# A change to a kernel

A Trainium2 kernel in Tile for eight cores. Each change is traced through the code before it is run; then its result is given, and at the end why.

## The inputs

From the reference program:

~~~python
kernel_name = 'mk_adj_ffn_d1_adj_r2_b4f3a0'
_drawn_inputs = setup_float32
def setup_float32(seed: int=0):
    np.random.seed(seed)
    _w = jnp.asarray
    def _rec_inputs():
        import jax
        import jax.numpy as jnp
        _gk = jax.random.key(0)
        x = -0.0002928 + 1 * jax.random.normal(jax.random.fold_in(_gk, 1), (3327, 256), jnp.float32)
        _a = jax.random.bernoulli(jax.random.fold_in(_gk, 2), 0.00480914, (3327, 3327))
        _af = _a.astype(jnp.float32)
        adj = _af
        return (x, adj)
    x, adj = _rec_inputs()
    def _L0_gnn_setup():
        import jax, jax.numpy as jnp
        import numpy as np
        N = 4096
        D_IN = 256
        HEADS = 8
        DPH = 256 // HEADS
        EDGE_P = 0.01
        key = jax.random.key(0)
        k1, k2, k3 = jax.random.split(key, 3)
        H = jax.random.normal(k1, (N, D_IN), dtype=jnp.float32)
        adj = (jax.random.uniform(k2, (N, N)) < EDGE_P).astype(jnp.float32)
        limit = float(np.sqrt(6.0 / (D_IN + DPH)))
        W = jax.random.uniform(k3, (HEADS, D_IN, DPH), jnp.float32, -limit, limit)
        b = jnp.zeros((HEADS, DPH), jnp.float32)
        return {'H': H, 'adj': adj, 'W': W, 'b': b}
    _L0_gnn_all = _L0_gnn_setup()
    _L0_gnn_in = {k: v for k, v in _L0_gnn_all.items() if k in ('W', 'b')}
    del _L0_gnn_all
    def _L0_ffn_setup():
        import jax, jax.numpy as jnp
        import numpy as np
        B, S, D, H, E = (4, 512, 256, 1024, 8)
        key = jax.random.key(0)
        ks = jax.random.split(key, 7)
        scale = 1.0 / np.sqrt(D)
        return {'x': jax.random.normal(ks[0], (B, S, D), dtype=jnp.float32), 'Wg': jax.random.normal(ks[1], (D, E), dtype=jnp.float32) * scale, 'bg': jnp.zeros((E,), dtype=jnp.float32), 'W1': jax.random.normal(ks[2], (E, D, H), dtype=jnp.float32) * scale, 'b1': jnp.zeros((E, H), dtype=jnp.float32), 'W2': jax.random.normal(ks[3], (E, H, D), dtype=jnp.float32) * (1.0 / np.sqrt(H)), 'b2': jnp.zeros((E, D), dtype=jnp.float32)}
    _L0_ffn_all = _L0_ffn_setup()
    _L0_ffn_in = {k: v for k, v in _L0_ffn_all.items() if k in ('Wg', 'bg', 'W1', 'b1', 'W2', 'b2')}
    del _L0_ffn_all
    return {'x': x, 'adj': adj, 'L0_gnn_W': _L0_gnn_in['W'], 'L0_gnn_b': _L0_gnn_in['b'], 'L0_ffn_Wg': _L0_ffn_in['Wg'], 'L0_ffn_bg': _L0_ffn_in['bg'], 'L0_ffn_W1': _L0_ffn_in['W1'], 'L0_ffn_b1': _L0_ffn_in['b1'], 'L0_ffn_W2': _L0_ffn_in['W2'], 'L0_ffn_b2': _L0_ffn_in['b2']}
def setup_float32(seed=0):
    import zlib
    import numpy as np
    out = dict(_drawn_inputs(seed))
    spreads = {'L0_gnn_b': (0.0, 0.403),
     'L0_ffn_bg': (0.0, 0.721),
     'L0_ffn_b1': (0.0, 0.8),
     'L0_ffn_b2': (0.0, 0.8)}
    factors = {}
    for name, (base, spread) in spreads.items():
        noise = np.random.default_rng([zlib.crc32(name.encode()), seed]).standard_normal(out[name].shape)
        drawn = base * np.exp(spread * noise) if base else spread * noise
        out[name] = jnp.asarray(drawn.astype(out[name].dtype))
    for name, factor in factors.items():
        out[name] = (out[name] * factor).astype(out[name].dtype)
    return out
def setup_inputs():
    return {k: jnp.asarray(v).astype(jnp.bfloat16) for k, v in setup_float32(0).items()}
~~~

## The kernel

This version passes the check below.

~~~python
import numpy as np
import ml_dtypes
import concourse.bass as bass
import concourse.tile as tile
from concourse import mybir
from concourse.kernels.custom_comms.mesh import tile_mesh_allgather_device
F32, BF16, F16, I32 = mybir.dt.float32, mybir.dt.bfloat16, mybir.dt.float16, mybir.dt.int32
ALU = mybir.AluOpType
ACTF = mybir.ActivationFunctionType
AX = mybir.AxisListType
ET = mybir.EngineType
N, D, E, H = 3327, 256, 8, 1024
TP, NT = 104, 4
R = TP * NT
NC = 26
GROUPS = [(0, 2)] + [(c, c + 4) for c in range(2, 26, 4)]
CAP = 64
NOV = 6
NB = E + NOV
NQ = NB // 2
SLOTS = NB * CAP
FAR = 4096.0
EPS = 1e-5
def row_start(r):
    return r * (N - R) // 7
def input_shard_spec():
    return {}
def _consts():
    c = np.zeros((128, 128 + TP + 128 + 128 + 32), np.float32)
    c[:, :128] = np.eye(128)
    k, m = np.meshgrid(np.arange(TP), np.arange(TP), indexing="ij")
    c[:TP, 128:128 + TP] = (k < m)
    c[:, 128 + TP:256 + TP] = 1.0
    c[:, 256 + TP:384 + TP] = 1.0 / D
    c[:, 384 + TP:] = np.tile(CAP * np.arange(E), NT)
    h = np.zeros((128, SLOTS + TP), np.float16)
    h[:, :SLOTS] = np.arange(SLOTS)
    h[:TP, SLOTS:] = np.eye(TP)
    w8 = np.tile(8.0 - np.arange(E), NT)
    jr = np.repeat(np.arange(NOV), E)
    thr = np.tile(np.arange(1, NOV + 1) * CAP, E)
    ex = np.tile(np.arange(E), NOV)
    k64 = CAP * np.arange(E) - (FAR + CAP * (E - 1))
    f = np.concatenate([w8, jr, thr, ex, np.ones(E), k64])
    f = np.broadcast_to(f, (128, f.size))
    f = np.concatenate([f, np.arange(128)[:, None] + 128 * np.arange(NQ)[None, :]], axis=1)
    return c.astype(ml_dtypes.bfloat16), h, np.ascontiguousarray(f.astype(np.float32))
def kernel(tc, ins, outs):
    nc = tc.nc
    V, S, G, PE = nc.vector, nc.scalar, nc.gpsimd, nc.tensor
    out = outs[0]
    x, adj = ins["x"], ins["adj"]
    cb, ch, cf = _consts()
    cb_d = nc.inline_tensor(cb, name="cb")
    ch_d = nc.inline_tensor(ch, name="ch")
    cf_d = nc.inline_tensor(cf, name="cf")
    pid = nc.sync.partition_id()
    start = nc.sync.snap((pid * (N - R)) // 7, min_val=0, max_val=N - R)
    with (
        tc.sbuf_pool(name="const", bufs=1) as cp,
        tc.sbuf_pool(name="big", bufs=1) as bp,
        tc.sbuf_pool(name="work", bufs=3) as wp,
        tc.psum_pool(name="pp", bufs=1) as pp,
        tc.manual_schedule(),
    ):
        S.preload_act_table_set("natural_log_exp_and_others")
        cbf = cp.tile([128, cb.shape[1]], BF16, name="cbf")
        ident = cbf[:, 0:128]
        tri = cbf[0:TP, 128:128 + TP]
        ones = cbf[:, 128 + TP:256 + TP]
        onesd = cbf[:, 256 + TP:384 + TP]
        e64row = cbf[0:1, 384 + TP:416 + TP]
        xr = bp.tile([128, NC, D], BF16, name="xr")
        at = bp.tile([128, NC, R], BF16, name="at")
        def load_x(g):
            c0, c1 = GROUPS[g]
            lo, hi = c0 * 128, min(c1 * 128, N)
            full = (hi - lo) // 128
            nc.sync.dma_start(xr[:, c0:c0 + full, :],
                              x[lo:lo + full * 128, :].rearrange("(c p) d -> p c d", p=128))
            if lo + full * 128 < hi:
                nc.sync.dma_start(xr[:, c1 - 1, :], x[N - 128:N, :])
        def load_adj(g):
            c0, c1 = GROUPS[g]
            lo, hi = c0 * 128, min(c1 * 128, N)
            if hi - lo < (c1 - c0) * 128:
                nc.sync.dma_start_transpose(at[:, c0:c1 - 1, :], adj[bass.ds(start, R), lo:lo + (c1 - 1 - c0) * 128])
                nc.sync.dma_start_transpose(at[:, c1 - 1:c1, :], adj[bass.ds(start, R), N - 128:N])
            else:
                nc.sync.dma_start_transpose(at[:, c0:c1, :], adj[bass.ds(start, R), lo:hi])
        xl = bp.tile([TP, NT, D], BF16, name="xl")
        gw = cp.tile([128, 2, 8, 32], BF16, name="gw")
        gwf = [gw[:, k, :, :].rearrange("p h e -> p (h e)") for k in range(2)]
        br = cp.tile([82, 128], BF16, name="br")
        wg = cp.tile([128, 2, E], BF16, name="wg")
        gb = cp.tile([1, 2, D], BF16, name="gb")
        bg = cp.tile([TP, E], BF16, name="bg")
        cfs = cp.tile([128, cf.shape[1]], F32, name="cfs")
        chs = cp.tile([128, ch.shape[1]], F16, name="chs")
        G.dma_start(br[0:64, :], ins["L0_ffn_b1"][:, :].rearrange("e (c p) -> (e c) p", p=128))
        G.dma_start(br[64:80, :], ins["L0_ffn_b2"][:, :].rearrange("e (c p) -> (e c) p", p=128))
        G.dma_start(br[80:82, :], ins["L0_gnn_b"][:, :].rearrange("h e -> (h e)").rearrange("(c p) -> c p", p=128))
        G.dma_start(wg[:], ins["L0_ffn_Wg"][:, :].rearrange("(k p) e -> p k e", p=128))
        G.dma_start(gb[:], ins["L0_gnn_b"][:, :].rearrange("h e -> (h e)").unsqueeze(0).unsqueeze(0)
                    .broadcast_to([1, 2, D]))
        G.dma_start(bg[:], ins["L0_ffn_bg"][:].unsqueeze(0).broadcast_to([TP, E]))
        load_x(0)
        load_x(1)
        load_adj(0)
        nc.sync.dma_start(cbf[:], cb_d[:, :])
        for k in range(2):
            nc.sync.dma_start(gw[:, k, :, :],
                              ins["L0_gnn_W"][:, k * 128:(k + 1) * 128, :].rearrange("h p e -> p h e"))
        load_x(2)
        load_adj(1)
        nc.sync.dma_start(xl[:], x[bass.ds(start, R), :].rearrange("(t p) d -> p t d", t=NT))
        load_x(3)
        load_adj(2)
        load_x(4)
        load_adj(3)
        load_x(5)
        load_adj(4)
        load_x(6)
        load_adj(5)
        load_adj(6)
        nc.sync.dma_start(cfs[:], cf_d[:, :])
        nc.sync.dma_start(chs[:], ch_d[:, :])
        iota = chs[:, 0:SLOTS]
        ident16 = chs[0:TP, SLOTS:SLOTS + TP]
        w8v = cfs[0:TP, 0:32].rearrange("p (t e) -> p t e", e=E)
        jrs = cfs[:, 32:80].rearrange("p (j e) -> p j e", e=E)
        thrs = cfs[:, 80:128].rearrange("p (e i) -> p e i", i=NOV)
        exs = cfs[:, 128:176].rearrange("p (j e) -> p j e", e=E)
        on8 = cfs[:, 176:184]
        k64 = cfs[0:TP, 184:192]
        iop = cfs[:, 192:192 + NQ]
        w1 = bp.tile([128, E, 2, H], BF16, name="w1")
        w2 = bp.tile([128, E, 8, D], BF16, name="w2")
        for e in range(E):
            nc.sync.dma_start(w1[:, e, :, :], ins["L0_ffn_W1"][e].rearrange("(k p) h -> p k h", p=128))
            nc.sync.dma_start(w2[:, e, :, :], ins["L0_ffn_W2"][e].rearrange("(c p) d -> p c d", p=128))
        wov1 = bp.tile([128, 4, 2, H], BF16, name="wov1")
        wov2 = bp.tile([128, 4, 8, D], BF16, name="wov2")
        xn = bp.tile([128, NC, D], BF16, name="xn")
        zt = bp.tile([128, 2, R], BF16, name="zt")
        epst = cp.tile([128, 1], F32, name="epst")
        G.memset(epst[:], EPS)
        warm = cp.tile([128, 512], BF16, name="warm")
        V.memset(warm[:], 0.0)
        zrow = warm[0:1, 0:32]
        x2 = [pp.tile([TP, 2, D], F32, name=f"x2{i}") for i in range(2)]
        def misc(shape, dtype, name):
            return pp.tile(shape, dtype, name=name, tag="misc")
        wps = misc([128, 512], F32, "wps")
        for _ in range(15):
            PE.matmul(wps[:], lhsT=warm[:, 0:128], rhs=warm[:], start=True, stop=True)
        def rstd_of(var, n, p, tag):
            r = wp.tile([p, n], F32, name="rstd", tag=tag)
            S.activation(r[:], var, ACTF.Ln, bias=epst[0:p, :])
            S.activation(r[:], r[:], ACTF.Exp, scale=-0.5)
            return r
        NE = "AAGAAVGAAAGAA"
        def stats(g):
            c0, c1 = GROUPS[g]
            n = c1 - c0
            st = wp.tile([128, n, 6], F32, name="st", tag="st")
            mv = wp.tile([128, n, 2], F32, name="mv", tag="mv")
            for i in range(n):
                V.bn_stats(st[:, i, :], xr[:, c0 + i, :])
            for i in range(n):
                V.bn_aggr(mv[:, i, :], st[:, i, :])
            rstd = rstd_of(mv[:, :, 1], n, 128, "rstd")
            nmr = wp.tile([128, n], F32, name="nmr", tag="nmr")
            V.scalar_tensor_tensor(nmr[:], mv[:, :, 0], -1.0, rstd[:], op0=ALU.mult, op1=ALU.mult)
            return mv, rstd, nmr
        def norm(g, sts):
            mv, rstd, nmr = sts
            c0, c1 = GROUPS[g]
            for c in range(c0, c1):
                i = c - c0
                m = NE[c % 13]
                if m == "A":
                    S.activation(xn[:, c, :], xr[:, c, :], ACTF.Identity,
                                 bias=nmr[:, i:i + 1], scale=rstd[:, i:i + 1])
                else:
                    (V if m == "V" else G).tensor_scalar(
                        xn[:, c, :], xr[:, c, :], mv[:, i, 0:1], rstd[:, i:i + 1],
                        op0=ALU.subtract, op1=ALU.mult)
                if c == NC - 1:
                    V.memset(xn[0:1, c, :], 0.0)
        nbc = cp.tile([128, E, 10], F32, name="nbc")
        gbc = cp.tile([128, 2], F32, name="gbc")
        xlt = bp.tile([128, 2, R], BF16, name="xlt")
        wgh = cp.tile([128, 2, 2, E], BF16, name="wgh")
        gh = cp.tile([128, 2, 2, E], BF16, name="gh")
        with (
            tc.psum_pool(name="ptr", bufs=2) as ptr,
            tc.psum_pool(name="pz", bufs=1) as pz,
        ):
            zps = [pz.tile([128, R], F32, name=f"zps{k}") for k in range(2)]
            def mac(c):
                for k in range(2):
                    PE.matmul(zps[k][:], lhsT=xn[:, c, k * 128:(k + 1) * 128], rhs=at[:, c, :],
                              start=(c == 0), stop=(c == NC - 1))
            def split(dst, src):
                V.tensor_copy(dst[:, 0, :, :], src)
                V.tensor_tensor(dst[:, 1, :, :], src, dst[:, 0, :, :], op=ALU.subtract)
            pr = {}
            def prep_a():
                pr["cm"] = misc([128, 128], BF16, "cmpb")
                PE.transpose(pr["cm"][:, 0:82], br[:], ident[0:82, 0:82])
                pr["wtp"] = ptr.tile([128, 2, D], BF16, name="wtp", tag="tr")
                for a in range(2):
                    for k in range(2):
                        PE.transpose(pr["wtp"][:, a, k * 128:(k + 1) * 128], gwf[k][:, a * 128:(a + 1) * 128], ident)
            def prep_b():
                pb = pr["cm"]
                V.tensor_scalar(nbc[:, :, 0:8], pb[:, 0:64].rearrange("p (e c) -> p e c", c=8),
                                -1.0, None, op0=ALU.mult)
                V.tensor_scalar(nbc[:, :, 8:10], pb[:, 64:80].rearrange("p (e c) -> p e c", c=2),
                                -1.0, None, op0=ALU.mult)
                V.tensor_copy(gbc[:], pb[:, 80:82])
                pr["wt"] = cp.tile([128, 2, D], BF16, name="wt")
                S.copy(pr["wt"][:], pr["wtp"][:])
            def prep_c():
                pr["cm"] = misc([128, E], F32, "cm")
                for k in range(2):
                    PE.matmul(pr["cm"][:], lhsT=onesd, rhs=wg[:, k, :], start=(k == 0), stop=(k == 1))
                pr["xl"] = ptr.tile([128, 2, R], BF16, name="xltp", tag="tr")
                for k in range(2):
                    for t in range(NT):
                        PE.transpose(pr["xl"][:, k, t * TP:(t + 1) * TP], xl[:, t, k * 128:(k + 1) * 128],
                                     ident[0:TP, 0:TP])
            def prep_d():
                wgc = cp.tile([128, 2, E], F32, name="wgc")
                V.tensor_tensor(wgc[:], wg[:], pr["cm"][:].unsqueeze(1).broadcast_to([128, 2, E]), op=ALU.subtract)
                split(wgh, wgc[:])
                for k in range(2):
                    S.activation(xlt[:, k, :], pr["xl"][:, k, :], ACTF.Identity, bias=gbc[:, k:k + 1])
            def prep_e():
                gp = misc([128, 2, E], F32, "gp")
                wt = pr["wt"]
                for k in range(2):
                    for a in range(2):
                        for h in range(2):
                            PE.matmul(gp[:, k, :], lhsT=wt[:, a, k * 128:(k + 1) * 128], rhs=wgh[:, h, a, :],
                                      start=(a == 0 and h == 0), stop=(a == 1 and h == 1))
                pr["gp"] = gp
            def prep_f():
                gs = cp.tile([128, 2, E], F32, name="gs")
                V.tensor_copy(gs[:], pr["gp"][:])
                split(gh, gs[:])
            def prep_x2():
                for i in range(2):
                    PE.matmul(x2[i][:].rearrange("p t d -> p (t d)"), lhsT=ones[0:1, 0:TP],
                              rhs=gb[:].rearrange("p t d -> p (t d)"), start=True, stop=False)
                    for u in range(2):
                        PE.matmul(x2[i][:, u, :], lhsT=ident[0:TP, 0:TP], rhs=xl[:, 2 * i + u, :],
                                  start=False, stop=False)
            def prep_lg():
                lg = misc([TP, NT, E], F32, "lg")
                PE.matmul(lg[:].rearrange("p t e -> p (t e)"), lhsT=ones[0:1, 0:TP], rhs=zrow,
                          start=True, stop=False)
                for t in range(NT):
                    for k in range(2):
                        for h in range(2):
                            PE.matmul(lg[:, t, :], lhsT=xlt[:, k, t * TP:(t + 1) * TP], rhs=wgh[:, h, k, :],
                                      start=False, stop=False)
                return lg
            sts = {}
            NG = len(GROUPS)
            for g in range(NG + 1):
                if g < NG:
                    sts[g] = stats(g)
                if g >= 1:
                    norm(g - 1, sts.pop(g - 1))
                if g == 3:
                    prep_b()
                if g == 4:
                    prep_d()
                if g == 5:
                    prep_f()
                if g >= 1:
                    for c in range(*GROUPS[g - 1]):
                        mac(c)
                if g == 2:
                    prep_a()
                if g == 3:
                    prep_c()
                    prep_x2()
                if g == 4:
                    prep_e()
                if g == 5:
                    lg = prep_lg()
            V.tensor_copy(zt[:, 0, :], zps[0][:])
            S.copy(zt[:, 1, :], zps[1][:])
        xn2 = bp.tile([TP, NT, D], BF16, name="xn2")
        P = bp.tile([TP, NT, SLOTS], BF16, name="P")
        PT = bp.tile([128, NQ, R], BF16, name="PT")
        slB = bp.tile([128, 2, R], F16, name="slB")
        xs = bp.tile([128, NQ, 2, 128], BF16, name="xs")
        yb = bp.tile([128, NQ, D], BF16, name="yb")
        with (
            tc.psum_pool(name="ph", bufs=2) as ph,
            tc.psum_pool(name="p1", bufs=1) as p1,
        ):
            st2 = cp.tile([TP, NT, 6], F32, name="st2")
            mv2 = cp.tile([TP, NT, 2], F32, name="mv2")
            for t in range(NT):
                for k in range(2):
                    PE.matmul(x2[t // 2][:, t % 2, :], lhsT=zt[:, k, t * TP:(t + 1) * TP], rhs=gwf[k],
                              start=False, stop=(t % 2 == 1 and k == 1))
            for t in range(NT):
                for k in range(2):
                    for h in range(2):
                        PE.matmul(lg[:, t, :], lhsT=zt[:, k, t * TP:(t + 1) * TP], rhs=gh[:, h, k, :],
                                  start=False, stop=(t == NT - 1 and k == 1 and h == 1))
            def dummies(n):
                d = ph.tile([128, 512], F32, name="dmy", tag="hp")
                for _ in range(n):
                    PE.matmul(d[:], lhsT=warm[:, 0:128], rhs=warm[:], start=True, stop=True)
            dummies(12)
            for t in range(NT):
                V.bn_stats(st2[:, t, :], x2[t // 2][:, t % 2, :])
            for t in range(NT):
                V.bn_aggr(mv2[:, t, :], st2[:, t, :])
            rstd2 = rstd_of(mv2[:, :, 1], NT, TP, "rstd2")
            l = cp.tile([TP, NT, E], F32, name="l")
            V.tensor_tensor(l[:], lg[:], rstd2[:].unsqueeze(2).broadcast_to([TP, NT, E]), op=ALU.mult)
            nmr2 = cp.tile([TP, NT], F32, name="nmr2")
            V.tensor_tensor(l[:], l[:], bg[:].unsqueeze(1).broadcast_to([TP, NT, E]), op=ALU.add)
            V.scalar_tensor_tensor(nmr2[:], mv2[:, :, 0], -1.0, rstd2[:], op0=ALU.mult, op1=ALU.mult)
            mx = cp.tile([TP, NT], F32, name="mx")
            V.tensor_reduce(mx[:], l[:], axis=AX.X, op=ALU.max)
            for t in range(NT):
                S.activation(xn2[:, t, :], x2[t // 2][:, t % 2, :], ACTF.Identity,
                             bias=nmr2[:, t:t + 1], scale=rstd2[:, t:t + 1])
            def bct(a, p=TP):
                return a.unsqueeze(2).broadcast_to([p, NT, E])
            oh = cp.tile([TP, NT, E], F32, name="oh")
            ohb = cp.tile([TP, NT, E], BF16, name="ohb")
            fi = cp.tile([TP, NT], F32, name="fi")
            V.tensor_tensor(oh[:], l[:], bct(mx[:]), op=ALU.is_equal)
            V.tensor_tensor(oh[:], oh[:], w8v, op=ALU.mult)
            V.tensor_reduce(fi[:], oh[:], axis=AX.X, op=ALU.max)
            V.tensor_tensor(ohb[:], w8v, bct(fi[:]), op=ALU.is_equal)
            cnt = misc([128, 2, 32], F32, "cnt")
            rk = cnt[0:TP, 0, :].rearrange("p (t e) -> p t e", e=E)
            PE.matmul(cnt[0:TP, 0, :], lhsT=ones[0:1, 0:TP], rhs=e64row, start=True, stop=False)
            PE.matmul(cnt[0:TP, 0, :], lhsT=tri, rhs=ohb[:].rearrange("p t e -> p (t e)"), start=False, stop=False)
            for t in range(NT - 1):
                PE.matmul(rk[:, t + 1:, :], lhsT=ones[0:TP, 0:TP],
                          rhs=ohb[:, t:t + 1, :].broadcast_to([TP, NT - 1 - t, E]),
                          start=False, stop=(t == NT - 2))
            for t in range(NT):
                PE.matmul(cnt[:, 1, 0:E], lhsT=ones[0:TP, :], rhs=ohb[:, t, :], start=(t == 0), stop=(t == NT - 1))
            dummies(6)
            lim = cp.tile([TP, NT], F32, name="lim")
            V.tensor_scalar(lim[:], fi[:], -float(CAP), float(CAP * (E + 1)), op0=ALU.mult, op1=ALU.add)
            dl = cp.tile([TP, NT, E], F32, name="dl")
            V.tensor_tensor(dl[:], l[:], bct(mx[:]), op=ALU.subtract)
            S.activation(dl[:], dl[:], ACTF.Exp)
            rs = cp.tile([TP, NT, E], F32, name="rs")
            rr = cp.tile([TP, NT], F32, name="rr")
            V.tensor_tensor(rs[:], rk, ohb[:], op=ALU.mult)
            V.tensor_reduce(rr[:], rs[:], axis=AX.X, op=ALU.add)
            um = cp.tile([TP, NT], F32, name="um")
            slo = cp.tile([TP, NT], F32, name="slo")
            V.tensor_tensor(um[:], rr[:], lim[:], op=ALU.is_ge)
            V.scalar_tensor_tensor(slo[:], um[:], FAR, rr[:], op0=ALU.mult, op1=ALU.add)
            M = E * CAP
            for lo, hi in ((0, 128), (128, M)):
                for t in range(NT):
                    V.tensor_scalar(P[:, t, lo:hi], iota[0:TP, lo:hi], slo[:, t:t + 1], None, op0=ALU.is_equal)
            ge = cp.tile([128, E, NOV], F32, name="ge")
            ke = cp.tile([128, E], F32, name="ke")
            ki = cp.tile([128, E], F32, name="ki")
            kx = cp.tile([128, E], F32, name="kx")
            kb = cp.tile([TP, E], F32, name="kb")
            shi = cp.tile([TP, NT], F32, name="shi")
            sl16 = cp.tile([TP, 2, NT], F16, name="sl16")
            se = cp.tile([TP, NT], F32, name="se")
            def slot_tables():
                V.tensor_tensor(ge[:], cnt[:, 1, 0:E].unsqueeze(2).broadcast_to([128, E, NOV]), thrs, op=ALU.is_gt)
                V.tensor_reduce(se[:], dl[:], axis=AX.X, op=ALU.add)
                V.tensor_reduce(ke[:], ge[:], axis=AX.X, op=ALU.add)
                with nc.allow_low_precision(reason="score in fp16"):
                    V.reciprocal(sl16[:, 1, :], se[:])
                V.tensor_tensor_scan(ki[:], on8, ke[:], 0.0, op0=ALU.mult, op1=ALU.add)
                V.tensor_tensor(kx[:], ki[:], ke[:], op=ALU.subtract)
                V.scalar_tensor_tensor(kb[:], kx[0:TP, :], float(CAP), k64, op0=ALU.mult, op1=ALU.subtract)
                V.tensor_tensor(rs[:], ohb[:], kb[:].unsqueeze(1).broadcast_to([TP, NT, E]), op=ALU.mult)
                V.tensor_reduce(shi[:], rs[:], axis=AX.X, op=ALU.add)
                V.tensor_tensor(shi[:], shi[:], rr[:], op=ALU.add)
                V.scalar_tensor_tensor(shi[:], um[:], -FAR, shi[:], op0=ALU.mult, op1=ALU.add)
                V.tensor_tensor(sl16[:, 0, :], slo[:], shi[:], op=ALU.min)
            a0 = cp.tile([128, NOV, E], F32, name="a0")
            a1 = cp.tile([128, NOV, E], F32, name="a1")
            bov = cp.tile([128, NOV, 10], F32, name="bov")
            bpr = cp.tile([128, NOV, 10, E], F32, name="bpr")
            exf = cp.tile([1, NOV], F32, name="exf")
            exi = cp.tile([1, NOV + 1], I32, name="exi")
            def overflow_tables():
                def bj(a):
                    return a.unsqueeze(1).broadcast_to([128, NOV, E])
                V.tensor_tensor(a0[:], jrs, bj(kx[:]), op=ALU.is_ge)
                V.tensor_tensor(a1[:], jrs, bj(ki[:]), op=ALU.is_ge)
                V.tensor_tensor(a0[:], a0[:], a1[:], op=ALU.subtract)
                G.tensor_tensor(bpr[:], a0[:].unsqueeze(2).broadcast_to([128, NOV, 10, E]),
                                nbc[:].rearrange("p e c -> p c e").unsqueeze(1).broadcast_to([128, NOV, 10, E]),
                                op=ALU.mult)
                V.tensor_tensor(a1[0:1], a0[0:1], exs[0:1], op=ALU.mult)
                V.tensor_reduce(exf[:], a1[0:1], axis=AX.X, op=ALU.add)
                V.tensor_copy(exi[:, 0:NOV], exf[:])
                V.tensor_copy(exi[:, NOV:NOV + 1], ki[0:1, E - 1:E])
                V.tensor_reduce(bov[:], bpr[:], axis=AX.X, op=ALU.add)
                for t in range(NT):
                    V.tensor_scalar(P[:, t, M:], iota[0:TP, M:], shi[:, t:t + 1], None, op0=ALU.is_equal)
            def broadcast_slots():
                for j in range(2):
                    sp = misc([128, R], F32, "sp")
                    for t in range(NT):
                        PE.matmul(sp[:, t * TP:(t + 1) * TP], lhsT=sl16[:, j, t:t + 1].broadcast_to([TP, 128]),
                                  rhs=ident16, start=True, stop=True)
                    S.copy(slB[:, j, :], sp[:])
            def unsort_table(q):
                V.scalar_tensor_tensor(PT[:, q, :], slB[:, 0, :], iop[:, q:q + 1], slB[:, 1, :],
                                       op0=ALU.is_equal, op1=ALU.mult)
            def sort(q):
                xp = p1.tile([128, 2, 128], F32, name="xp", tag="xp")
                for k in range(2):
                    for t in range(NT):
                        PE.matmul(xp[:, k, :], lhsT=xn2[:, t, k * 128:(k + 1) * 128],
                                  rhs=P[:, t, q * 128:(q + 1) * 128], start=(t == 0), stop=(t == NT - 1))
                S.copy(xs[:, q, :, :], xp[:])
            hts, yss = {}, {}
            def load_overflow(j0, j1):
                _, exv = nc.values_load_multi_w_load_instructions(
                    exi[0:1, j0:j1], engines=(ET.SP,), min_val=0, max_val=E - 1)
                for j in range(j0, j1):
                    ev = exv[j - j0]
                    nc.sync.dma_start(wov1[:, j % 4, :, :], ins["L0_ffn_W1"][bass.ds(ev, 1)]
                                      .rearrange("o (k p) h -> p (o k) h", p=128))
                    nc.sync.dma_start(wov2[:, j % 4, :, :], ins["L0_ffn_W2"][bass.ds(ev, 1)]
                                      .rearrange("o (c p) d -> p (o c) d", p=128))
            def weights(b):
                if b < E:
                    return w1[:, b], w2[:, b], nbc[:, b, :]
                return wov1[:, (b - E) % 4], wov2[:, (b - E) % 4], bov[:, b - E, :]
            def ffn1(b):
                w1e, _, nb = weights(b)
                q, i = divmod(b, 2)
                hp = ph.tile([128, 8, CAP], F32, name="hp", tag="hp")
                ht = wp.tile([128, 8, CAP + 1], BF16, name="ht", tag="ht")
                hts[b] = ht
                for c in range(8):
                    for k in range(2):
                        PE.matmul(hp[:, c, :], lhsT=w1e[:, k, c * 128:(c + 1) * 128],
                                  rhs=xs[:, q, k, i * CAP:(i + 1) * CAP], start=(k == 0), stop=(k == 1))
                G.tensor_scalar(ht[:, :, CAP], nb[:, 0:8], -1.0, None, op0=ALU.mult)
                V.tensor_tensor(ht[:, :, 0:CAP], hp[:], nb[:, 0:8].unsqueeze(2).broadcast_to([128, 8, CAP]),
                                op=ALU.max)
            def ffn2(b):
                _, w2e, nb = weights(b)
                q, i = divmod(b, 2)
                ht = hts.pop(b)
                yp = (misc([128, 2, CAP + 1], F32, "yp1") if i else
                      p1.tile([128, 2, CAP + 1], F32, name="yp", tag="yp"))
                for d in range(2):
                    for c in range(8):
                        PE.matmul(yp[:, d, :], lhsT=w2e[:, c, d * 128:(d + 1) * 128], rhs=ht[:, c, :],
                                  start=(c == 0), stop=(c == 7))
                c1 = wp.tile([128, 2], F32, name="c1", tag="c1")
                V.tensor_tensor(c1[:], yp[:, :, CAP], nb[:, 8:10], op=ALU.subtract)
                if i == 0:
                    yss[q] = wp.tile([128, 2, 128], BF16, name="ysq", tag="ysq")
                for d in range(2):
                    S.activation(yss[q][:, d, i * CAP:(i + 1) * CAP], yp[:, d, 0:CAP], ACTF.Identity,
                                 bias=c1[:, d:d + 1])
            def back(q):
                ysq = yss.pop(q)
                yt = p1.tile([128, D], BF16, name="yt", tag="yt")
                for d in range(2):
                    PE.transpose(yt[:, d * 128:(d + 1) * 128], ysq[:, d, :], ident)
                S.copy(yb[:, q, :], yt[:])
            def unsort(q):
                for t in range(NT):
                    PE.matmul(x2[t // 2][:, t % 2, :], lhsT=PT[:, q, t * TP:(t + 1) * TP], rhs=yb[:, q, :],
                              start=False, stop=(q >= NQ - 2 and t % 2 == 1), skip_group_check=True)
            NB0, NQ0 = NB - 2, NQ - 1
            sort(0)
            for b in range(NB0 + 4):
                if b < NB0:
                    ffn1(b)
                    if b % 2 == 0 and b // 2 + 1 < NQ0:
                        sort(b // 2 + 1)
                if 0 <= b - 1 < NB0:
                    ffn2(b - 1)
                if b == 0:
                    slot_tables()
                if b == 1:
                    broadcast_slots()
                if b == 2:
                    unsort_table(0)
                if b == 3:
                    overflow_tables()
                    load_overflow(0, 4)
                if b % 2 == 1 and 1 <= b // 2 < NQ0:
                    unsort_table(b // 2)
                if b >= 3 and (b - 3) % 2 == 0 and (b - 3) // 2 < NQ0:
                    back((b - 3) // 2)
                if b >= 4 and (b - 4) % 2 == 0 and (b - 4) // 2 < NQ0:
                    unsort((b - 4) // 2)
            nov = nc.values_load(exi[0:1, NOV:NOV + 1], engines=(ET.PE, ET.DVE, ET.Activation, ET.Pool, ET.SP),
                                 min_val=0, max_val=NOV)
            with tc.If(nov > NOV - 2):
                load_overflow(NOV - 2, NOV)
                unsort_table(NQ - 1)
                sort(NQ - 1)
                for b in (NB - 2, NB - 1):
                    ffn1(b)
                for b in (NB - 2, NB - 1):
                    ffn2(b)
                back(NQ - 1)
                unsort(NQ - 1)
            fin = bp.tile([TP, NT * D], BF16, name="fin")
            S.copy(fin[:, 0:2 * D], x2[0][:].rearrange("p t d -> p (t d)"))
            V.tensor_copy(fin[:, 2 * D:], x2[1][:].rearrange("p t d -> p (t d)"))
        every = bp.tile([TP, 8, NT * D], BF16, name="every")
        tile_mesh_allgather_device(tc, every[:], fin[:], "R p f -> S p R f", replica_groups=[list(range(8))])
        for r in range(8):
            (nc.sync if r % 2 == 0 else nc.scalar).dma_start(
                out[row_start(r):row_start(r) + R, :].rearrange("(t p) d -> p t d", t=NT),
                every[:, r, :].rearrange("p (t d) -> p t d", t=NT))
~~~

## The check

Each version is built for the chip and then run in the instruction-level simulator with its race detector on. The run must end, and the outputs must be finite and agree with the reference within bounds. A version can fail by a data race, a semaphore race, a deadlock, NaN or inf, wrong values, a read of memory that it has not written, or a refusal by the build. The simulator fills memory that was never written with NaN and refuses most reads of bytes that still belong to an earlier tile. Tile gives a tile its slot at its first write; tiles of one tag take their slots in the order in which the code first writes them, while other ready work may be reordered; a deadlock over slots is found when the kernel is built.

## Change 1, to the kernel above

~~~diff
--- before.py
+++ after.py
@@ -106,21 +106,21 @@
         G.dma_start(bg[:], ins["L0_ffn_bg"][:].unsqueeze(0).broadcast_to([TP, E]))
         load_x(0)
         load_x(1)
+        load_x(2)
         load_adj(0)
         nc.sync.dma_start(cbf[:], cb_d[:, :])
+        load_x(3)
+        load_adj(1)
         for k in range(2):
             nc.sync.dma_start(gw[:, k, :, :],
                               ins["L0_gnn_W"][:, k * 128:(k + 1) * 128, :].rearrange("h p e -> p h e"))
-        load_x(2)
-        load_adj(1)
+        load_x(4)
+        load_adj(2)
         nc.sync.dma_start(xl[:], x[bass.ds(start, R), :].rearrange("(t p) d -> p t d", t=NT))
-        load_x(3)
-        load_adj(2)
-        load_x(4)
+        load_x(5)
+        load_x(6)
         load_adj(3)
-        load_x(5)
         load_adj(4)
-        load_x(6)
         load_adj(5)
         load_adj(6)
         nc.sync.dma_start(cfs[:], cf_d[:, :])
@@ -169,9 +169,13 @@
                 V.bn_stats(st[:, i, :], xr[:, c0 + i, :])
             for i in range(n):
                 V.bn_aggr(mv[:, i, :], st[:, i, :])
+            return mv
+        def scales(g, mv):
+            n = GROUPS[g][1] - GROUPS[g][0]
             rstd = rstd_of(mv[:, :, 1], n, 128, "rstd")
             nmr = wp.tile([128, n], F32, name="nmr", tag="nmr")
-            V.scalar_tensor_tensor(nmr[:], mv[:, :, 0], -1.0, rstd[:], op0=ALU.mult, op1=ALU.mult)
+            G.tensor_tensor(nmr[:], mv[:, :, 0], rstd[:], op=ALU.mult)
+            G.tensor_scalar(nmr[:], nmr[:], -1.0, None, op0=ALU.mult)
             return mv, rstd, nmr
         def norm(g, sts):
             mv, rstd, nmr = sts
@@ -271,9 +275,11 @@
             NG = len(GROUPS)
             for g in range(NG + 1):
                 if g < NG:
-                    sts[g] = stats(g)
+                    mv = stats(g)
                 if g >= 1:
                     norm(g - 1, sts.pop(g - 1))
+                if g < NG:
+                    sts[g] = scales(g, mv)
                 if g == 3:
                     prep_b()
                 if g == 4:
@@ -380,42 +386,48 @@
             shi = cp.tile([TP, NT], F32, name="shi")
             sl16 = cp.tile([TP, 2, NT], F16, name="sl16")
             se = cp.tile([TP, NT], F32, name="se")
-            def slot_tables():
-                V.tensor_tensor(ge[:], cnt[:, 1, 0:E].unsqueeze(2).broadcast_to([128, E, NOV]), thrs, op=ALU.is_gt)
-                V.tensor_reduce(se[:], dl[:], axis=AX.X, op=ALU.add)
-                V.tensor_reduce(ke[:], ge[:], axis=AX.X, op=ALU.add)
-                with nc.allow_low_precision(reason="score in fp16"):
-                    V.reciprocal(sl16[:, 1, :], se[:])
-                V.tensor_tensor_scan(ki[:], on8, ke[:], 0.0, op0=ALU.mult, op1=ALU.add)
-                V.tensor_tensor(kx[:], ki[:], ke[:], op=ALU.subtract)
-                V.scalar_tensor_tensor(kb[:], kx[0:TP, :], float(CAP), k64, op0=ALU.mult, op1=ALU.subtract)
-                V.tensor_tensor(rs[:], ohb[:], kb[:].unsqueeze(1).broadcast_to([TP, NT, E]), op=ALU.mult)
-                V.tensor_reduce(shi[:], rs[:], axis=AX.X, op=ALU.add)
-                V.tensor_tensor(shi[:], shi[:], rr[:], op=ALU.add)
-                V.scalar_tensor_tensor(shi[:], um[:], -FAR, shi[:], op0=ALU.mult, op1=ALU.add)
-                V.tensor_tensor(sl16[:, 0, :], slo[:], shi[:], op=ALU.min)
             a0 = cp.tile([128, NOV, E], F32, name="a0")
             a1 = cp.tile([128, NOV, E], F32, name="a1")
             bov = cp.tile([128, NOV, 10], F32, name="bov")
             bpr = cp.tile([128, NOV, 10, E], F32, name="bpr")
             exf = cp.tile([1, NOV], F32, name="exf")
             exi = cp.tile([1, NOV + 1], I32, name="exi")
-            def overflow_tables():
-                def bj(a):
-                    return a.unsqueeze(1).broadcast_to([128, NOV, E])
-                V.tensor_tensor(a0[:], jrs, bj(kx[:]), op=ALU.is_ge)
+            def bj(a):
+                return a.unsqueeze(1).broadcast_to([128, NOV, E])
+            def recip():
+                with nc.allow_low_precision(reason="score in fp16"):
+                    V.reciprocal(sl16[:, 1, :], se[:])
+            def last_tables():
+                yield V.tensor_tensor(ge[:], cnt[:, 1, 0:E].unsqueeze(2).broadcast_to([128, E, NOV]), thrs,
+                                      op=ALU.is_gt)
+                yield V.tensor_reduce(ke[:], ge[:], axis=AX.X, op=ALU.add)
+                yield V.tensor_tensor_scan(ki[:], on8, ke[:], 0.0, op0=ALU.mult, op1=ALU.add)
+                yield V.tensor_tensor(kx[:], ki[:], ke[:], op=ALU.subtract)
                 V.tensor_tensor(a1[:], jrs, bj(ki[:]), op=ALU.is_ge)
-                V.tensor_tensor(a0[:], a0[:], a1[:], op=ALU.subtract)
+                yield V.tensor_tensor(a0[:], jrs, bj(kx[:]), op=ALU.is_ge)
+                V.scalar_tensor_tensor(kb[:], kx[0:TP, :], float(CAP), k64, op0=ALU.mult, op1=ALU.subtract)
+                V.tensor_copy(exi[:, NOV:NOV + 1], ki[0:1, E - 1:E])
+                yield V.tensor_tensor(a0[:], a0[:], a1[:], op=ALU.subtract)
+                V.tensor_tensor(rs[:], ohb[:], kb[:].unsqueeze(1).broadcast_to([TP, NT, E]), op=ALU.mult)
                 G.tensor_tensor(bpr[:], a0[:].unsqueeze(2).broadcast_to([128, NOV, 10, E]),
                                 nbc[:].rearrange("p e c -> p c e").unsqueeze(1).broadcast_to([128, NOV, 10, E]),
                                 op=ALU.mult)
-                V.tensor_tensor(a1[0:1], a0[0:1], exs[0:1], op=ALU.mult)
-                V.tensor_reduce(exf[:], a1[0:1], axis=AX.X, op=ALU.add)
-                V.tensor_copy(exi[:, 0:NOV], exf[:])
-                V.tensor_copy(exi[:, NOV:NOV + 1], ki[0:1, E - 1:E])
-                V.tensor_reduce(bov[:], bpr[:], axis=AX.X, op=ALU.add)
+                yield V.tensor_tensor(a1[0:1], a0[0:1], exs[0:1], op=ALU.mult)
+                V.tensor_reduce(shi[:], rs[:], axis=AX.X, op=ALU.add)
+                yield V.tensor_reduce(exf[:], a1[0:1], axis=AX.X, op=ALU.add)
+                V.tensor_tensor(shi[:], shi[:], rr[:], op=ALU.add)
+                yield V.tensor_copy(exi[:, 0:NOV], exf[:])
+                load_overflow(0, 4)
+                V.scalar_tensor_tensor(shi[:], um[:], -FAR, shi[:], op0=ALU.mult, op1=ALU.add)
+                yield V.tensor_reduce(se[:], dl[:], axis=AX.X, op=ALU.add)
+                V.tensor_tensor(sl16[:, 0, :], slo[:], shi[:], op=ALU.min)
+                yield recip()
+                broadcast_slots()
                 for t in range(NT):
-                    V.tensor_scalar(P[:, t, M:], iota[0:TP, M:], shi[:, t:t + 1], None, op0=ALU.is_equal)
+                    yield V.tensor_scalar(P[:, t, M:], iota[0:TP, M:], shi[:, t:t + 1], None, op0=ALU.is_equal)
+                yield V.tensor_reduce(bov[:], bpr[:], axis=AX.X, op=ALU.add)
+                for q in range(NQ - 1):
+                    yield unsort_table(q)
             def broadcast_slots():
                 for j in range(2):
                     sp = misc([128, R], F32, "sp")
@@ -488,29 +500,27 @@
                     PE.matmul(x2[t // 2][:, t % 2, :], lhsT=PT[:, q, t * TP:(t + 1) * TP], rhs=yb[:, q, :],
                               start=False, stop=(q >= NQ - 2 and t % 2 == 1), skip_group_check=True)
             NB0, NQ0 = NB - 2, NQ - 1
+            LAG = 7
             sort(0)
-            for b in range(NB0 + 4):
+            fill = last_tables()
+            for b in range(NB0 + 1):
                 if b < NB0:
                     ffn1(b)
                     if b % 2 == 0 and b // 2 + 1 < NQ0:
                         sort(b // 2 + 1)
-                if 0 <= b - 1 < NB0:
+                if b >= 1:
                     ffn2(b - 1)
-                if b == 0:
-                    slot_tables()
-                if b == 1:
-                    broadcast_slots()
-                if b == 2:
-                    unsort_table(0)
-                if b == 3:
-                    overflow_tables()
-                    load_overflow(0, 4)
-                if b % 2 == 1 and 1 <= b // 2 < NQ0:
-                    unsort_table(b // 2)
-                if b >= 3 and (b - 3) % 2 == 0 and (b - 3) // 2 < NQ0:
+                for _ in range(3 if b else 1):
+                    next(fill, None)
+                if b >= 3 and b % 2 == 1:
                     back((b - 3) // 2)
-                if b >= 4 and (b - 4) % 2 == 0 and (b - 4) // 2 < NQ0:
-                    unsort((b - 4) // 2)
+                if b >= LAG:
+                    unsort(b - LAG) if b - LAG < NQ0 else None
+            for _ in fill:
+                pass
+            back(NQ0 - 1)
+            for q in range(NB0 + 1 - LAG, NQ0):
+                unsort(q)
             nov = nc.values_load(exi[0:1, NOV:NOV + 1], engines=(ET.PE, ET.DVE, ET.Activation, ET.Pool, ET.SP),
                                  min_val=0, max_val=NOV)
             with tc.If(nov > NOV - 2):
~~~

### Trace

1. The diff, hunk by hunk.
   - Load order: `load_x(2)`…`load_x(6)` move earlier on the SP queue, into disjoint column ranges of `xr`. The `at` transposes keep their relative order.
   - `stats` now returns `mv`. A new `scales(g, mv)` makes `rstd` and `nmr`, with `nmr` on GpSimd in two instructions (tags "rstd", "nmr").
   - Group loop: `scales(g)` runs after `norm(g - 1)`.
   - `slot_tables` and `overflow_tables` become the generator `last_tables`. Among others it touches `ge, ke, ki, kx, a0, a1, kb, rs, shi, exi, se, sl16, P, bov, PT`, and the PSUM tag "misc" through `broadcast_slots`.
   - Main loop: 13 trips, `LAG = 7`, generator steps 1 then 3 per trip, `unsort(b - LAG)`, then a tail of `back(NQ0 - 1)` and a range of `unsort`.

2. Loads. Does a consumer lose its producer? `stats(g)` reads `xr[:, c0 + i, :]` and `mac(c)` reads `at[:, c, :]`. Every group's `load_x` and `load_adj` is still traced before the compute loop, so each read has an earlier write to depend on. `cbf`, `gw` and `xl` are still loaded there too. All transposes are issued from SP, so they are one stream; the Trainium skill's DMA page confines the crossbar corruption to transposes from two different streams. Closed.

3. `scales`. Are the new GpSimd operands legal? `G.tensor_tensor(nmr[:], mv[:, :, 0], rstd[:], op=ALU.mult)` has SBUF operands only, `mv` being a stepped F32 view, so the ban on PSUM for GpSimd is not met. `G.tensor_scalar(nmr[:], nmr[:], -1.0, None, ...)` works in place on the same shape. Each core works on its own 16 partitions for both, so the second reads what the same core wrote, and Tile supplies the wait. The value is -(mean·rstd), as before. Closed.

4. Slots of "st", "mv", "rstd", "nmr" with 3 buffers. At trip g, `stats(g)` takes one `mv`; `norm(g-1)` reads the previous `mv`, `rstd` and `nmr`; then `scales(g)` takes new `rstd` and `nmr`. At most two generations are alive. At g = 7, `if g < NG` skips both calls, and `sts.pop(6)` finds what trip 6 stored. Closed.

5. Names in `last_tables`. It calls `load_overflow`, `broadcast_slots` and `unsort_table`, defined further down. The body first runs at `next(fill, None)` in the loop, after `fill = last_tables()`, when all three exist. Closed.

6. Yields counted: ge 1, ke 2, ki 3, kx 4, a0 5, difference 6, a1 7, exf 8, exi 9, se 10, recip 11, P 12–15, bov 16, `unsort_table(0..5)` 17–22. Trip 0 takes 1; each later trip takes 3. After b = 3 the count is 10, after b = 5 it is 16, after b = 7 it is 22, so the generator's visible work ends at b = 7.

7. Data order inside the generator. `ki` (3) precedes `kx` (4), the `a1` comparison and the `exi[:, NOV:NOV + 1]` copy. `kx` precedes `a0` and `kb`. `kb` precedes `rs`, `rs` precedes `shi`, and the `shi` add of `rr` and the `um` correction both precede `sl16[:, 0, :]`. `se` (10) precedes `recip` (11), and `broadcast_slots` follows `recip`, on resumption, when both halves of `sl16` are written. `bpr` on GpSimd reads the `a0` difference. `load_overflow(0, 4)` follows the copy of `exi[:, 0:NOV]`. Closed.

8. Deadlines of the generator. `sort(4)` reads `P[:, t, 512:640]` and is traced at b = 6; P columns from `M` = 512 are written by step 15, at b = 5. `ffn1(8)` at b = 8 needs `bov` (16, b = 5) and `wov1` slots (loads at b = 3). `unsort(0)` at b = 7 needs `PT[:, 0]` (17, b = 6). `PT[:, 5]` comes at 22, b = 7. All are early enough.

9. "misc", one buffer. Could `yp1` or `sp` be first written while `cnt` still has readers? The last reader of `cnt` is `ge`, traced at b = 0; the earlier `rk` read is older still. The first `yp1` comes with `ffn2(1)` at b = 2. `broadcast_slots` runs at the resumption after step 11, at b = 4, after that trip's `ffn2(3)`, whose `yp1` readers are already traced. Each `sp` is read by `S.copy(slB[:, j, :], sp[:])` before the next tile. No later reader waits behind a new writer. Closed.

10. `ysq`, 3 buffers. `yss[q]` is created in `ffn2(2q)` at b = 2q + 1, finished at b = 2q + 2, and popped by `back(q)` at b = 2q + 3, where `ysq` of q + 1 already exists. Two are alive. At b = 11 `back(4)` runs; `back(5)` cannot be in the loop because b = 13 is outside `range(NB0 + 1)`. It stands after the loop and pops `yss[5]`, which b = 11 and 12 filled. Closed for the slots.

11. `yb` and `unsort`. Is each `yb[:, q, :]` written by `back(q)` before `unsort(q)` reads it? `back(q)` is at b = 2q + 3; `unsort(q)` is at b = q + 7.
    - q = 0: written at 3, read at 7.
    - q = 2: written at 7, read at 9.
    - q = 3: written at 9, read at 10.
    - q = 4: written at 11, read at 11, and `back` stands above `unsort` in the trip.
    - q = 5: `unsort(b - LAG) if b - LAG < NQ0 else None` at b = 12 gives 12 − 7 = 5, and 5 < 6 holds, so `unsort(5)` is traced in the loop. `back(NQ0 - 1)`, that is `back(5)`, is traced only after it.

12. Does the tail repair the order? `for q in range(NB0 + 1 - LAG, NQ0)` is `range(6, 6)`, which is empty. So pair 5's only `unsort` precedes its only `back`. `yb` is one `bp` tile, written only by `S.copy(yb[:, q, :], yt[:])`; at b = 12 columns q = 0..4 hold data and q = 5 has never been written. The later `back(5)` write orders itself after that read as a write after read, which protects nothing.

13. What the read meets. `unsort(5)` streams `rhs=yb[:, q, :]` with q = 5 into `x2[0]` and `x2[1]` for every t. It is unconditional, outside `tc.If`, so even empty overflow slots do not avoid it. A zero in `PT` does not cleanse NaN: 0 × NaN is NaN, which would accumulate into both `x2` banks. `yb` is in a pool opened at the start, so no released tile explains those bytes; they are unwritten memory.

14. Remaining places. In the `tc.If` block, `load_overflow(4, 6)` reuses `wov` slots 0 and 1, whose readers `ffn1(8)`, `ffn2(8)`, `ffn1(9)`, `ffn2(9)` are traced earlier. `exi[0:1, NOV:NOV + 1]` is written at step 5's resumption. Both are sound.

15. Weighing. The moves of tables, slots and scales hold. The one fault is certain on every schedule: the matmuls of `unsort(5)` at b = 12 read `yb[:, 5, :]`, which nothing has written. The NaN in `x2` would be only its consequence, so the forecast is a failure by a read of never-written memory.

Verdict before the run: it reads memory that it has not written, or goes out of bounds (chance of passing: 3 in 100).

### Result

The version read memory that it had not written, or went out of bounds.

~~~text
concourse.bass_interp.WorkerFailure: Worker process crashed during simulation: 1 (exit code 1), 2 (exit code 1), 3 (exit code 1), 4 (exit code 1), 5 (exit code 1), 6 (exit code 1), 7 (exit code 1), 8 (exit code 1)
Worker 1 raised RuntimeError: Attempt to read data for sbuf tensor yb_470 (id: 66) accessed memory that's uninitialized
(The other workers' errors are in this exception's `raised`, and on stderr.)
~~~

## Trying a fix

Steps 11 to 13 found this. The message's sbuf tensor `yb_470` is the tile `yb`; worker 1 read its columns q = 5 in `unsort(5)` at b = 12, before `back(5)`. With `LAG = 8` that call falls into the existing tail, `range(5, 6)`, after `back(NQ0 - 1)`.

~~~diff
--- before.py
+++ after.py
@@ -501,5 +501,5 @@
                               start=False, stop=(q >= NQ - 2 and t % 2 == 1), skip_group_check=True)
             NB0, NQ0 = NB - 2, NQ - 1
-            LAG = 7
+            LAG = 8
             sort(0)
             fill = last_tables()
~~~

Now `unsort(q)` for q = 0..4 runs at b = 8..12, while `back(q)` runs at b = 3, 5, 7, 9, 11, and pair 5 is unsorted once, after its `back`. Each pair is still added exactly once. No new tile or slot is needed, and every `PT` column that the loop and the tail read is traced by b = 7. What remains is a fault hidden behind the first, in the rearranged tables or scales, which the recount does not show. Chance of passing: 93 in 100.

The patched version passed the check.

The run confirms that the patch cures the fault; the patched version was not run on a chip. It gives up one trip of lead: `unsort(0)` to `unsort(4)` each come one trip later than with `LAG = 7`, and the change's shorter loop stays. Bounding the call in the loop at `NQ0 - 1` and giving pair 5 to the tail would be another place to mend. The message names `yb_470` only; that its columns q = 5 were read follows from the code.

## Why change 1 failed

Tile orders accesses by the order in which the code traces them, so a write traced after a read only waits for that read and cannot supply it.

Before the change `back(q)` came at b = 2q + 3 and `unsort(q)` at b = 2q + 4, in a loop of `NB0 + 4` trips, so each pair was written one trip before it was read.

A chip would meet the fault too: the matmuls would multiply leftover SBUF bytes by `PT[:, 5, :]` into `x2`, and any row whose slot lies in pair 5 would never get its real expert output (not run).

The trace in hindsight. Steps 11 to 13 decided it, and they hold, as do the 22 yields of step 6 and the end of the fill at b = 7. The result settles that the unwritten read is what fails first, and that no NaN comparison or build refusal came before it. The patched version leaves the moved tables, the load order and `scales` as they were, so the closings of steps 2 to 10 agree with its run.

To carry over. When a software-pipelined loop is shortened and its last stage moved to a tail, list the trip at which each index is produced and consumed, the last index above all, and check that each is consumed once and after it is produced, in the loop or in the tail. An empty tail is a fault only where an index still needs it, as pair 5 did here.
